# A change to a kernel

A Trainium2 kernel in raw Bass. Each change is traced through the code before it is run; then its result is given, and at the end why.

## The inputs

From the reference program:

~~~python
kernel_name = 'mk_adj_ffn_d1_adj_r2_5b52dc'
~~~

The reference program's inputs, by name, type and shape:

~~~text
x: float32 [64, 128, 128]
adj: int32 [128, 128]
L0_gnn_Wq: float32 [128, 128]
L0_gnn_bq: float32 [128]
L0_gnn_Wk: float32 [128, 128]
L0_gnn_bk: float32 [128]
L0_gnn_Wv: float32 [128, 128]
L0_gnn_bv: float32 [128]
L0_gnn_Wo: float32 [128, 128]
L0_gnn_bo: float32 [128]
L0_gnn_gamma: float32 [128]
L0_gnn_beta: float32 [128]
L0_ffn_Wr: float32 [128, 8]
L0_ffn_W1s: float32 [128, 512]
L0_ffn_b1s: float32 [512]
L0_ffn_W2s: float32 [512, 128]
L0_ffn_b2s: float32 [128]
L0_ffn_W1p: float32 [8, 128, 512]
L0_ffn_b1p: float32 [8, 512]
L0_ffn_W2p: float32 [8, 512, 128]
L0_ffn_b2p: float32 [8, 128]
~~~

## The kernel

This version passes the check below. Parts that the changes do not touch are left out, as marked.

~~~python
from contextlib import ExitStack
import concourse.bass as bass
from concourse import mybir
F32 = mybir.dt.float32
BF16 = mybir.dt.bfloat16
I32 = mybir.dt.int32
U32 = mybir.dt.uint32
ALU = mybir.AluOpType
ACT = mybir.ActivationFunctionType
AX_X = mybir.AxisListType.X
P = 128
EPS = 1e-5
MASKED = -1e30
NOWHERE = 1 << 20
def build_program(nc, x, adj, Wq, bq, Wk, bk, Wv, bv, Wo, bo, gamma, beta,
                  Wr, W1s, b1s, W2s, b2s, W1p, b1p, W2p, b2p, out):
    B = x.shape[0]
    HEADS = 4
    HD = P // HEADS
    E = Wr.shape[1]
    F = W1s.shape[1]
    FC = F // P
    TG = 4
    GROUPS = B // TG
    TOKENS = B * P
    W = TG * P
    ST = 2 * P
    REGION = TOKENS + ST
    TILES = 2 * TOKENS // ST + E
    IDLE_ROW = E * REGION
    SHARED_TILES = TOKENS // ST
    RW = 2 * P + 2
    SCALE = float(HD) ** -0.5
    assert GROUPS % 2 == 0 and TILES % 4 == 0
    slots = nc.dram_tensor("slots", [E * REGION + ST, RW], BF16).ap()
    pairs = nc.dram_tensor("pairs", [2 * TOKENS, P], F32).ap()
    with ExitStack() as ctx:
        def sb(name, shape, dt=F32):
            return ctx.enter_context(nc.sbuf_tensor(name, shape, dt))
        def sem(name):
            return ctx.enter_context(nc.semaphore(name))
        ident = sb("ident", [P, P])
        ident_h = sb("ident_h", [P, P], BF16)
        before = sb("before", [P, P], BF16)
# ... lines 45 to 49 left out
        NB = (E + 1) * FC
# ... lines 51 to 65 left out
        x_all = sb("x_all", [P, B, P])
        xh_all = sb("xh_all", [P, TOKENS], BF16)
        xl_all = sb("xl_all", [P, TOKENS], BF16)
        w1 = sb("w1", [P, (E + 1) * FC * 2, P], BF16)
        w2 = sb("w2", [P, (E + 1) * FC * 2, P], BF16)
        delta = sb("delta", [P, B])
        weight1, weight2 = sb("weight1", [P, B]), sb("weight2", [P, B])
# ... lines 73 to 108 left out
        J = TILES
# ... lines 110 to 113 left out
        tmp88 = sb("tmp88", [P, E, E])
        upto = sb("upto", [P, E])
        jump = sb("jump", [P, E])
        j_i = sb("j_i", [P, J], I32)
        j_f = sb("j_f", [P, J])
        past = sb("past", [P, J, E])
        jumps = sb("jumps", [P, J, E])
        e_f, r_f, r_g = sb("e_f", [P, J]), sb("r_f", [P, J]), sb("r_g", [P, J])
        tile_expert = sb("tile_expert", [P, J], I32)
        tile_row = sb("tile_row", [P, J], I32)
        end_i = sb("end_i", [P, E], I32)
        xg = sb("xg", [P, 8, 2, RW], BF16)
        xg_ids = xg[:, :, :, :].bitcast(U32)
        xgT = sb("xgT", [P, 2, 2, ST], BF16)
        over = k_wide[:, :, :, :, :].rearrange("p q t h m -> p (q t h m)")
        NH = 2 * FC * ST
        hid = over[:, 0:NH].rearrange("p (q c n) -> p q c n", q=2, c=FC)
        hid_h = over[:, NH:2 * NH].bitcast(BF16).rearrange("p (q c n) -> p q c n", q=4, c=FC)
        hid_l = qk[:, :, :].rearrange("p a n -> p (a n)").bitcast(BF16).rearrange("p (q c n) -> p q c n", q=4, c=FC)
        y = w_stage[:, :, :].rearrange("p q (a b d) -> p (q a) b d", a=2, b=2)
        yg = sb("yg", [P, 3, 2, 2 * P])
        part = v1[:, :, :, :, :].rearrange("p q t h d -> p (q t h d)")[:, 0:3 * ST].rearrange(
            "p (q a d) -> p q a d", q=3, a=2)
        res = sb("res", [P, 3, 2, P])
        bank = [ctx.enter_context(nc.psum_tensor(f"bank{n}", [P, 512], F32)) for n in range(4)]
        wide = ctx.enter_context(nc.psum_tensor("wide", [P, 4, 512], F32))
        ps_s = wide[:, 0:2, :].rearrange("p q (h m) -> p q h m", h=HEADS)
        ps_av = wide[:, 2:4, 0:HEADS * (HD + 1)].rearrange("p q (h d) -> p q h d", h=HEADS)
        ps_pT, ps_o, ps_m, ps_n = bank
        ps_logit = ps_o[:, 0:TG * E].rearrange("p (t e) -> p t e", t=TG)
        ps_before = ps_o[:, 64:64 + TG * E].rearrange("p (t e) -> p t e", t=TG)
        ps_total = ps_o[:, 128:128 + E]
        ps_h = wide[:, :, :].rearrange("p b n -> p (b n)").rearrange("p (q c n) -> p q c n", q=2, c=FC)
        ps_y = bank[0][:, 0:ST].rearrange("p (a d) -> p a d", a=2)
        ps_xT = [bank[2][:, 0:ST].bitcast(BF16).rearrange("p (h n) -> p h n", h=2),
                 bank[3][:, 0:ST].bitcast(BF16).rearrange("p (h n) -> p h n", h=2)]
        s_apart = sem("s_apart")
        s_c = sem("s_c")
        s_x = sem("s_x")
        s_kz = [sem("s_kz0"), sem("s_kz1")]
        s_w = [sem("s_w0"), sem("s_w1")]
        s_pool_c = sem("s_pool_c")
        s_cast_c = sem("s_cast_c")
        s_pe_c = sem("s_pe_c")
        s_act_c = sem("s_act_c")
        s_crow = sem("s_crow")
        s_ln = sem("s_ln")
        s_var = [sem(f"s_var{n}") for n in range(3)]
        s_pl = sem("s_pl")
        s_rstd = [sem(f"s_rstd{n}") for n in range(3)]
        s_shift = {0: sem("s_shift0"), 2: sem("s_shift2")}
        s_xn = sem("s_xn")
        s_xT, s_xTc = sem("s_xT"), sem("s_xTc")
        s_q, s_k, s_v = sem("s_q"), sem("s_k"), sem("s_v")
        s_qc, s_kc, s_vc = sem("s_qc"), sem("s_kc"), sem("s_vc")
        s_score, s_max, s_exp = sem("s_score"), sem("s_max"), sem("s_exp")
        s_pT, s_pTc = sem("s_pT"), sem("s_pTc")
        s_av, s_inv, s_attn = sem("s_av"), sem("s_inv"), sem("s_attn")
# ... lines 172 to 177 left out
        s_logit, s_route, s_chosen = sem("s_logit"), sem("s_route"), sem("s_chosen")
        s_before, s_place, s_slot = sem("s_before"), sem("s_place"), sem("s_slot")
        s_id = sem("s_id")
        s_sent = [sem("s_sent0"), sem("s_sent1")]
        s_wh, s_wl = sem("s_wh"), sem("s_wl")
        s_list = sem("s_list")
        s_pad = sem("s_pad")
        s_soft, s_wt = sem("s_soft"), sem("s_wt")
# ... lines 186 to 189 left out
        s_hs = sem("s_hs")
        s_hl = [sem("s_hl0"), sem("s_hl1")]
        s_y, s_yc = sem("s_y"), sem("s_yc")
        s_back = [sem(f"s_back{n}") for n in range(4)]
        s_yg = [sem(f"s_yg{n}") for n in range(3)]
        s_part, s_res = sem("s_part"), sem("s_res")
        s_out = [sem(f"s_out{n}") for n in range(3)]
        UNITS = 2 * (E + 1)
        UNITS_PER_STEP = 3
        STEPS = GROUPS + 5
        LOOP_FROM = 6
        LOOP_TO = GROUPS - 2
        X_PIECES = [0, 1, 2, 4, 8, 12, GROUPS]
        EARLY = 8
        X_FROM, L_FROM, T_END = EARLY, EARLY + TILES, TILES + SHARED_TILES
        L_TILES = SHARED_TILES - EARLY
        BEGIN_AFTER = {STEPS - 4: [0, 1], STEPS - 3: [2, 3], STEPS - 2: [4, 5], STEPS - 1: [6, 7]}
        assert EARLY == 8 and L_FROM % 8 == 0 and L_TILES == 24
        def norms_before(s, order, n):
            lag = {0: -2, 1: 2, 2: 3}
            if isinstance(s, int):
                total = sum(min(max(s - lag[k], 0), GROUPS) for k in range(3))
                return total + [k for k in order if active(s, lag[k])].index(n)
            return (s + 2) + (s - 2) + (s - 3) + order.index(n)
        def apart(eng):
            eng.sem_inc(s_apart, 1)
        def steps(eng, step, tile_step=None):
            def plain(s):
                step(s, lambda k: (s + k) // 2, s % 2)
                for n in BEGIN_AFTER.get(s, ()):
                    if tile_step:
                        tile_step(n, n // 8, n % 8)
            for s in range(-2, LOOP_FROM):
                plain(s)
            with eng.Fori(0, (LOOP_TO - LOOP_FROM) // 2) as i:
                for u in range(2):
                    s = LOOP_FROM + u
                    step(i * 2 + s, lambda k: i + (s + k) // 2, s % 2)
            for s in range(LOOP_TO, STEPS):
                plain(s)
        def tiles(eng, tile_step):
            def plain(lo, hi):
                for n in range(lo, hi):
                    tile_step(n, n // 8, n % 8)
            def loop(lo, hi, unit, kind):
                with eng.Fori(lo // unit, hi // unit) as i:
                    for q in range(unit):
                        tile_step(i * unit + q, i, q, kind)
# ... lines 238 to 242 left out
        def kind_of(n, kind):
            if not isinstance(n, int):
                return kind
            if n < 0 or n >= T_END:
                return None
            return "early" if n < X_FROM else "expert" if n < L_FROM else "shared"
        def active(s, stage):
            return not isinstance(s, int) or 0 <= s - stage < GROUPS
        def later(g, n):
            return not isinstance(g, int) or g >= n
        def graph(s, t, ahead=0):
            k = s * TG + (t + ahead - TG)
            return k if not isinstance(k, int) or 0 <= k < B else None
        block = ctx.enter_context(nc.Block())
        @block.sync
        def _(sp):
            def load_x(piece):
                lo, hi = X_PIECES[piece] * TG, X_PIECES[piece + 1] * TG
                if piece:
                    sp.wait_ge(s_x, piece * 16)
                sp.dma_start(x_all[:, lo:hi, :], x[lo:hi, :, :].rearrange("t p d -> p t d")).then_inc(s_x, 16)
            def load_unit(u):
                e, q = u // 2 - 1, u % 2
# ... lines 266 to 271 left out
                else:
                    src = W1s if e < 0 else W1p[e, :, :]
                sp.dma_start(dst, src).then_inc(s_w[q], 16)
            load_x(0)
            for dst, src in ((w_q, Wq), (w_k, Wk), (w_v, Wv), (w_o, Wo), (w_r, Wr), (adj_i, adj)):
                sp.dma_start(dst[:, :], src).then_inc(s_c, 16)
            for n, src in enumerate((bq, bk, bv)):
                sp.dma_start(bias_rows[NB + n:NB + n + 1, :], src.rearrange("(a p) -> a p", a=1)).then_inc(s_c, 16)
            sp.dma_start(bias_rows[0:E * FC, :], b1p.rearrange("e (c p) -> (e c) p", p=P)).then_inc(s_c, 16)
            sp.dma_start(bias_rows[E * FC:NB, :], b1s.rearrange("(c p) -> c p", p=P)).then_inc(s_c, 16)
            for dst, src in ((bo_row, bo), (gamma_row, gamma), (beta_row, beta), (b2s_row, b2s)):
                sp.dma_start(dst[:, :], src.rearrange("(a d) -> a d", a=1).broadcast_to([P, P])).then_inc(s_c, 16)
            sp.dma_start(b2_rows[:, :, :].rearrange("p e d -> p (e d)"),
                         b2p.rearrange("(a e) d -> a (e d)", a=1).broadcast_to([P, E * P])).then_inc(s_c, 16)
# ... lines 286 to 304 left out
            steps(sp, step)
            sp.wait_ge(s_list, 1)
            for e in range(E):
                end = sp.value_load(end_i[0:1, e:e + 1], min_val=e * REGION, max_val=e * REGION + TOKENS)
# ... lines 309 to 312 left out
            sp.wait_ge(s_pad, 16 * (E + 1))
            sp.wait_ge(s_sent[0], 16 * TG * GROUPS)
            sp.wait_ge(s_sent[1], 16 * TG * GROUPS)
            sp.wait_ge(s_list, 3)
            def load_slots(j, i, q):
                if later(j, 8):
                    sp.wait_ge(s_gT, j - 7)
                    sp.wait_ge(s_back[q % 4], i * 64 + (q // 4 - 1) * 32)
                row = sp.value_load(tile_row[0:1, bass.ds(j, 1)], min_val=0, max_val=IDLE_ROW)
                sp.dma_start(xg[:, q, :, :],
                             slots[bass.ds(row, ST), :].rearrange("(a p) w -> p a w", p=P)).then_inc(s_xg[q], 16)
            for q in range(8):
                load_slots(q, 0, q)
# ... lines 326 to 330 left out
            def load_pairs(j, q):
                sp.dma_start(yg[:, q, :, :], pairs[bass.ds(j * (2 * ST), 2 * ST), :].rearrange(
                    "(a p k) d -> p a (k d)", p=P, k=2)).then_inc(s_yg[q], 16)
            def store(j, q):
                sp.wait_ge(s_res, j + 1)
                sp.dma_start(out[bass.ds(j * 2, 2), :, :].rearrange("a p d -> p a d"),
                             res[:, q, :, :]).then_inc(s_out[q], 16)
            LAST = SHARED_TILES - 5
# ... lines 339 to 351 left out
        def _(gp):
# ... lines 353 to 372 left out
            ORDER = (2, 1, 0)
            def inv_std(n, s, g):
                gp.wait_ge(s_var[n], g + 1)
                apart(gp)
                nc.gpsimd.tensor_scalar(var_eps[:, n, :], meanvar[:, n, :, 1], EPS, None, ALU.add).then_inc(s_pl, 1)
                if later(g, 1):
                    gp.wait_ge((s_xn, s_x1res, s_x2n)[n], g)
                gp.wait_ge(s_pl, norms_before(s, ORDER, n) + 1)
                nc.gpsimd.tensor_tensor(rstd[:, n, :], var_eps[:, n, :], minus_half[:, :],
                                        ALU.pow).then_inc(s_rstd[n], 1)
            def add_beta(g):
                gp.wait_ge(s_xn, g + 1)
                nc.gpsimd.tensor_tensor(x_all[:, bass.ds(g * TG, TG), :], x_all[:, bass.ds(g * TG, TG), :],
                                        beta_row[:, None, :].broadcast_to([P, TG, P]), ALU.add).then_inc(s_xbeta, 1)
            def split_unit(u):
                block_ = (E if u < 2 else u // 2 - 1) * FC * 2
                dst = (w2 if u % 2 else w1)[:, block_:block_ + FC * 2, :].rearrange("p (c h) d -> p c h d", h=2)
                src = w_stage[:, u % 2, :].rearrange("p (c d) -> p c d", c=FC)
                gp.wait_ge(s_w[u % 2], (u // 2 + 1) * 16)
                nc.gpsimd.tensor_copy(dst[:, :, 0, :], src).then_inc(s_wh, 1)
                gp.wait_ge(s_wh, u + 1)
                nc.gpsimd.tensor_tensor(dst[:, :, 1, :], src, dst[:, :, 0, :], ALU.subtract).then_inc(s_wl, 1)
            def send(par, choice, lo, hi):
                for t in range(lo, hi):
                    nc.gpsimd.indirect_dma_start(
                        out=slots[:, :], out_offset=bass.IndirectOffsetOnAxis(ap=slot[:, par, choice, t:t + 1], axis=0),
                        in_=rows[:, par, t, :], in_offset=None).then_inc(s_sent[choice], 16)
            def low_part(g):
                gp.wait_ge(s_xh, g + 1)
                nc.gpsimd.tensor_tensor(xl_all[:, bass.ds(g * W, W)], x2T[:, :], xh_all[:, bass.ds(g * W, W)],
                                        ALU.subtract).then_inc(s_xl, 1)
            def step(s, half, par):
                g, q = s - 5, 1 - par
                if active(s, 5):
                    nc.gpsimd.tensor_copy(row_ids[:, q, :, P], ids[:, bass.ds(g * TG, TG)]).then_inc(s_id, 1)
                    gp.wait_ge(s_slot, g + 1)
                    gp.wait_ge(s_rowl, g + 1)
# ... lines 410 to 437 left out
            def tile_step(n, i, q, kind=None):
                kind2 = kind_of(n - 2, kind)
                if kind2 == "expert":
                    gp.wait_ge(s_yc, n - 1)
                    apart(gp)
                    for a in range(2):
                        nc.gpsimd.indirect_dma_start(
                            out=pairs[:, :],
                            out_offset=bass.IndirectOffsetOnAxis(ap=xg_ids[:, (q - 2) % 8, a, P:P + 1], axis=0),
                            in_=y[:, (q - 2) % 4, a, :], in_offset=None, bounds_check=2 * TOKENS - 1,
                            oob_is_err=False).then_inc(s_back[(q - 2) % 4], 16)
                if kind_of(n, kind) == "shared":
                    gp.wait_ge(s_hs, n * 2 + (2 - 2 * L_FROM))
                    if isinstance(n, int) and n == L_FROM:
                        gp.wait_ge(s_hl[1], n)
                    if later(n, 4):
                        gp.wait_ge(s_y, n - 3)
                    nc.gpsimd.tensor_tensor(hid_l[:, q % 4, 2:4, :], hid[:, q % 2, 2:4, :], hid_h[:, q % 4, 2:4, :],
                                            ALU.subtract).then_inc(s_hl[1], 1)
            tiles(gp, tile_step)
        @block.scalar
        def _(act):
            def copy(out, in_, **kw):
                return nc.scalar.activation(out, in_, ACT.Identity, **kw)
# ... lines 462 to 466 left out
            def tile_of(n):
                return x_all[:, bass.ds(n, 1), :].rearrange("p a d -> p (a d)")
            def x_normed(g):
                act.wait_ge(s_shift[0], g + 1)
                if later(g, 1):
                    act.wait_ge(s_xT, g)
                for t in range(TG):
                    last = copy(xn[:, t * P:(t + 1) * P], tile_of(g * TG + t), bias=shift[:, 0, t:t + 1],
                                scale=rstd[:, 0, t:t + 1])
                last.then_inc(s_xn, 1)
            def x1_normed(g, par):
                act.wait_ge(s_shift[2], g + 1)
                if later(g, 2):
                    act.wait_ge(s_rowl, g - 1)
                for t in range(TG):
                    last = copy(x2n[:, par, t, :], tile_of(g * TG + t), bias=shift[:, 2, t:t + 1],
                                scale=rstd[:, 2, t:t + 1])
                last.then_inc(s_x2n, 1)
            def copy_xT(g):
                act.wait_ge(s_xT, g + 1)
                copy(xnT[:, :], ps_m[:, :]).then_inc(s_xTc, 1)
            def copy_qk(g, half, par):
                act.wait_ge(s_q, g + 1)
                copy(qT[:, par, :], ps_n[:, :], bias=bq_scaled[:, 0:1], scale=SCALE).then_inc(s_qc, 1)
                act.wait_ge(s_k, g + 1)
                if later(g, 2):
                    act.wait_ge(s_kz[par], half * 64)
                copy(kT[:, par, :], ps_m[:, :], bias=bias_cols[:, NB + 1:NB + 2]).then_inc(s_kc, 1)
            def copy_v(g, par):
                act.wait_ge(s_v, g + 1)
                copy(v1[:, par, :, :, 0:HD],
                     ps_n[:, :].rearrange("p (t h d) -> p t h d", t=TG, h=HEADS)).then_inc(s_vc, 1)
            def exponentials(k, q):
                act.wait_ge(s_max, k + 1)
                for h in range(HEADS):
                    last = nc.scalar.activation(probs[:, q, h, :], ps_s[:, q, h, :], ACT.Exp,
                                                bias=neg_max[:, q, h:h + 1])
                last.then_inc(s_exp, 1)
            def copy_probsT(k, q):
                act.wait_ge(s_pT, k + 1)
                copy(probsT[:, q, :], ps_pT[:, :]).then_inc(s_pTc, 1)
            def copy_attnT(g):
                act.wait_ge(s_oT, g + 1)
                copy(attnT[:, :], ps_m[:, :]).then_inc(s_oTc, 1)
            def row_high(g, par):
                if later(g, 2):
                    act.wait_ge(s_sent[1], (g - 1) * (16 * TG))
                copy(rows[:, par, :, 0:P], x2n[:, par, :, :]).then_inc(s_rowh, 1)
            def copy_x2T(g):
                act.wait_ge(s_x2T, g + 1)
                if later(g, 1):
                    act.wait_ge(s_xl, g)
                    act.wait_ge(s_logit, g)
                copy(x2T[:, :], ps_m[:, :]).then_inc(s_x2Tc, 1)
                copy(xh_all[:, bass.ds(g * W, W)], ps_m[:, :]).then_inc(s_xh, 1)
            def step(s, half, par):
                for t in range(TG):
                    if graph(s, t) is not None:
                        copy_probsT(graph(s, t), t % 2)
                    if t == 0 and active(s, 0):
                        copy_qk(s, half(0), par)
                    if graph(s, t, 2) is not None:
                        exponentials(graph(s, t, 2), t % 2)
                    if t == 0 and active(s, -1):
                        x_normed(s + 1)
                    if t == 1:
                        if active(s, 0):
                            copy_v(s, par)
                        if active(s, 4):
                            row_high(s - 4, par)
                        if active(s, 2):
                            copy_attnT(s - 2)
                    if t == 2:
                        if active(s, 3):
                            x1_normed(s - 3, 1 - par)
                        if active(s, -1):
                            copy_xT(s + 1)
                    if t == 3 and active(s, 3):
                        copy_x2T(s - 3)
            def tile_step(n, i, q, kind=None):
                kind0, kind1 = kind_of(n, kind), kind_of(n + 1, kind)
                par = q % 2
                if isinstance(n, int) and n == X_FROM:
                    act.wait_ge(s_gT, 1)
                    copy(xgT[:, 0, :, :], ps_xT[0]).then_inc(s_gTc, 1)
                if kind1 == "expert" and later(n, X_FROM):
                    j = n - (X_FROM - 1)
                    act.wait_ge(s_gT, j + 1)
                    if later(j, 2):
                        act.wait_ge(s_h, n * 2 - 2)
                    copy(xgT[:, 1 - par, :, :], ps_xT[1 - par]).then_inc(s_gTc, 1)
                if kind0 is None:
                    return
                if kind0 == "expert":
                    e = act.value_load(tile_expert[0:1, bass.ds(n - X_FROM, 1)], min_val=0, max_val=E - 1)
                for c in range(FC):
                    if c % 2 == 0:
                        act.wait_ge(s_h, n * 2 + (c // 2 + 1))
                        if later(n, 2):
                            act.wait_ge(s_hl[c // 2], n - 1)
                    col = bass.ds(e * FC + c, 1) if kind0 == "expert" else slice(E * FC + c, E * FC + c + 1)
                    nc.scalar.activation(hid[:, par, c, :], ps_h[:, par, c, :], ACT.Gelu,
                                         bias=bias_cols[:, col]).then_inc(s_hid, 1)
                if kind0 == "shared":
                    for b in range(2):
                        act.wait_ge(s_hid, n * 4 + (2 * b + 2))
                        if b == 0:
                            act.wait_ge(s_y, n - 3)
                        copy(hid_h[:, q % 4, 2 * b:2 * b + 2, :], hid[:, par, 2 * b:2 * b + 2, :]).then_inc(s_hs, 1)
            steps(act, step, tile_step)
            act.wait_ge(s_list, 3)
            nc.scalar.activation(weight2[:, :], delta[:, :], ACT.Exp).then_inc(s_soft, 1)
            tiles(act, tile_step)
        @block.vector
        def _(dve):
            dve.wait_ge(s_c, 16 * 16)
            dve.wait_ge(s_pool_c, 15)
            nc.vector.tensor_copy(ident_h[:, :], ident[:, :]).then_inc(s_cast_c, 1)
            nc.vector.tensor_scalar(mask_h[:, :], adj_i[:, :], 0, MASKED, ALU.is_equal, ALU.mult).then_inc(s_cast_c, 1)
# ... lines 586 to 596 left out
            ORDER = (2, 0, 1)
            def statistics(n, s, g, src):
                if later(g, 1):
                    dve.wait_ge(s_rstd[n], g)
                apart(dve)
# ... lines 602 to 608 left out
            def make_shift(n, g):
                dve.wait_ge(s_rstd[n], g + 1)
                nc.vector.scalar_tensor_tensor(shift[:, n, :], meanvar[:, n, :, 0], -1.0, rstd[:, n, :],
                                               ALU.mult, ALU.mult).then_inc(s_shift[n], 1)
            def max_rows(k, q):
                dve.wait_ge(s_score, k + 1)
                if later(k, 2):
                    dve.wait_ge(s_exp, k - 1)
                nc.vector.tensor_reduce(neg_max[:, q, :], ps_s[:, q, :, :], AX_X, ALU.max,
                                        negate=True).then_inc(s_max, 1)
            def normalise(k, par, t):
                dve.wait_ge(s_av, k + 1)
                nc.vector.reciprocal(inv_sum[:, t % 2, :], ps_av[:, t % 2, :, HD]).then_inc(s_inv, 1)
                dve.wait_ge(s_inv, k + 1)
                nc.vector.tensor_tensor(attn[:, par, t, :].rearrange("p (h d) -> p h d", h=HEADS),
                                        ps_av[:, t % 2, :, 0:HD],
                                        inv_sum[:, t % 2, :].unsqueeze(2).broadcast_to([P, HEADS, HD]),
                                        ALU.mult).then_inc(s_attn, 1)
# ... lines 627 to 629 left out
                def own(ins):
                    k[0] += 1
                    ins.then_inc(s_route, 1)
                    dve.wait_ge(s_route, o + k[0])
# ... lines 634 to 655 left out
            def route_2(g, par):
                o = g * 5
                dve.wait_ge(s_before, g + 1)
                nc.vector.tensor_tensor(place[:, :, :], ps_before, base[:, par, None, :].broadcast_to([P, TG, E]),
                                        ALU.add).then_inc(s_place, 1)
                nc.vector.tensor_tensor(base[:, 1 - par, :], ps_total, base[:, par, :], ALU.add).then_inc(s_place, 1)
                dve.wait_ge(s_place, o + 2)
                nc.vector.tensor_tensor(placed[:, 0, :, :], place[:, :, :], hot1[:, :, :], ALU.mult).then_inc(s_place, 1)
                nc.vector.tensor_tensor(placed[:, 1, :, :], place[:, :, :], hot2[:, :, :], ALU.mult).then_inc(s_place, 1)
                dve.wait_ge(s_place, o + 4)
                nc.vector.tensor_reduce(slot_f[:, :, :], placed[:, :, :, :], AX_X, ALU.add).then_inc(s_place, 1)
                dve.wait_ge(s_place, o + 5)
                if later(g, 2):
                    dve.wait_ge(s_sent[1], (g - 1) * (16 * TG))
                nc.vector.tensor_copy(slot[:, par, :, :], slot_f[:, :, :]).then_inc(s_slot, 1)
            def tile_of(n):
                return x_all[:, bass.ds(n, 1), :].rearrange("p a d -> p (a d)")
            def x_statistics(s, g):
                piece = max(n for n in range(len(X_PIECES) - 1) if not isinstance(g, int) or X_PIECES[n] <= g)
                dve.wait_ge(s_x, 16 * (piece + 1))
                statistics(0, s, g, lambda t: tile_of(g * TG + t))
            def projection(s, g):
                dve.wait_ge(s_proj, g + 1)
                if later(g, 1):
                    dve.wait_ge(s_scaled, g)
                nc.vector.tensor_tensor(proj[:, :, :], ps_n[:, :].rearrange("p (t d) -> p t d", t=TG),
                                        c_row[:, None, :].broadcast_to([P, TG, P]), ALU.add).then_inc(s_projc, 1)
                dve.wait_ge(s_projc, g + 1)
                statistics(1, s, g, lambda t: proj[:, t, :])
            def residual(s, g):
                dve.wait_ge(s_var[1], g + 1)
                if later(g, 1):
                    dve.wait_ge(s_x1res, g)
                for t in range(TG):
# ... lines 690 to 701 left out
            def row_low(g, par):
                dve.wait_ge(s_rowh, g + 1)
                nc.vector.tensor_tensor(rows[:, par, :, P:2 * P], x2n[:, par, :, :], rows[:, par, :, 0:P],
                                        ALU.subtract).then_inc(s_rowl, 1)
            def step(s, half, par):
                for t in range(TG):
                    if graph(s, t, -1) is not None:
                        normalise(graph(s, t, -1), par if t == 0 else 1 - par, (t - 1) % TG)
                    if graph(s, t, 2) is not None:
                        max_rows(graph(s, t, 2), t % 2)
                    if t == 0:
                        if active(s, -1):
                            make_shift(0, s + 1)
                        if active(s, 3):
                            residual(s, s - 3)
                    if t == 1 and active(s, 4):
                        route_1(s - 4)
                    if t == 2:
                        if active(s, 3):
                            make_shift(2, s - 3)
                        if active(s, 4):
                            row_low(s - 4, par)
                        if active(s, -2):
                            x_statistics(s, s + 2)
                    if t == 3:
                        if active(s, 4):
                            route_2(s - 4, par)
                        if active(s, 2):
                            projection(s, s - 2)
            def tile_step(n, i, q, kind=None):
                kind0, kind2 = kind_of(n, kind), kind_of(n - 2, kind)
                par = q % 2
                for b in range(2):
                    half_ = slice(2 * b, 2 * b + 2)
                    if kind0 in ("early", "expert"):
                        dve.wait_ge(s_hid, n * 4 + (2 * b + 2))
                        if b == 0 and later(n, 4):
                            dve.wait_ge(s_y, n - 3)
                        nc.vector.tensor_copy(hid_h[:, q % 4, half_, :], hid[:, par, half_, :]).then_inc(s_hh, 1)
                    if kind0 in ("early", "expert") or (kind0 == "shared" and b == 0):
                        if kind0 == "shared":
                            dve.wait_ge(s_hs, n * 2 + (b + 1 - 2 * L_FROM))
                        else:
                            dve.wait_ge(s_hh, n * 2 + (b + 1))
                        nc.vector.tensor_tensor(hid_l[:, q % 4, half_, :], hid[:, par, half_, :],
                                                hid_h[:, q % 4, half_, :],
                                                ALU.subtract).then_inc(s_hl[b], 1)
                if kind2 == "expert":
                    j = n - (2 + X_FROM)
                    e = dve.value_load(tile_expert[0:1, bass.ds(j, 1)], min_val=0, max_val=E - 1)
                    dve.wait_ge(s_y, n - 1)
                    if later(j, 4):
                        dve.wait_ge(s_back[(q - 2) % 4], i * 64 + ((q - 2 - X_FROM) // 4) * 32)
                    nc.vector.tensor_tensor(y[:, (q - 2) % 4, :, :], ps_y,
                                            b2_rows[:, bass.ds(e, 1), :].broadcast_to([P, 2, P]),
                                            ALU.add).then_inc(s_yc, 1)
                elif kind2:
                    tile = n - 2 if kind2 == "early" else n - (2 + TILES)
                    dve.wait_ge(s_y, n - 1)
                    nc.vector.tensor_tensor(x_all[:, bass.ds(tile * 2, 2), :], ps_y,
                                            x_all[:, bass.ds(tile * 2, 2), :], ALU.add).then_inc(s_yc, 1)
                if isinstance(n, int):
                    ready = {T_END - 4: (24, 25), T_END - 3: (26,), T_END - 2: (27, 28), T_END - 1: (29,),
                             T_END: (30,), T_END + 1: (31,)}
                    for j in ready.get(n, ()):
                        finish(j, j // 3, j % 3)
                elif kind == "shared":
                    first_i = (L_FROM + 4) // 4
                    for u in ((0, 1), (2,), (3, 4), (5,))[q]:
                        finish(i * 6 + (u - 6 * first_i), i * 2 + (u // 3 - 2 * first_i), u % 3)
            def finish(j, third, q):
                dve.wait_ge(s_yg[q], third * 16 + 16)
                dve.wait_ge(s_yc, j + 1 if isinstance(j, int) and j < EARLY else j + (TILES + 1))
                for a in range(2):
                    last = nc.vector.scalar_tensor_tensor(part[:, q, a, :], yg[:, q, a, 0:P],
                                                          weight1[:, bass.ds(j * 2 + a, 1)], tile_of(j * 2 + a),
                                                          ALU.mult, ALU.add)
                last.then_inc(s_part, 1)
                dve.wait_ge(s_part, j + 1)
                if later(third, 1):
                    dve.wait_ge(s_out[q], third * 16)
                for a in range(2):
                    last = nc.vector.scalar_tensor_tensor(res[:, q, a, :], yg[:, q, a, P:2 * P],
                                                          weight2[:, bass.ds(j * 2 + a, 1)], part[:, q, a, :],
                                                          ALU.mult, ALU.add)
                last.then_inc(s_res, 1)
            steps(dve, step, tile_step)
            k = [0]
            def own(ins):
                k[0] += 1
                ins.then_inc(s_wt, 1)
                dve.wait_ge(s_wt, k[0])
            end = base[:, GROUPS % 2, :]
            nc.vector.tensor_copy(end_i[:, :], end).then_inc(s_list, 1)
            own(nc.vector.tensor_tensor(count[:, :], end, region_start[:, :], ALU.subtract))
            own(nc.vector.tensor_scalar(ntile_i[:, :], count[:, :], ST / 2 - 0.5, 1.0 / ST, ALU.add, ALU.mult))
            own(nc.vector.tensor_copy(ntile[:, :], ntile_i[:, :]))
            own(nc.vector.tensor_tensor(tmp88[:, :, :], tri[:, :, :], ntile[:, None, :].broadcast_to([P, E, E]),
                                        ALU.mult))
            own(nc.vector.tensor_reduce(upto[:, :], tmp88[:, :, :], AX_X, ALU.add))
            own(nc.vector.tensor_scalar(jump[:, :], ntile[:, :], -float(ST), float(REGION), ALU.mult, ALU.add))
            own(nc.vector.tensor_tensor(past[:, :, :], j_f[:, :].unsqueeze(2).broadcast_to([P, J, E]),
                                        upto[:, None, :].broadcast_to([P, J, E]), ALU.is_ge))
# ... lines 805 to 807 left out
            own(nc.vector.tensor_reduce(r_f[:, :], jumps[:, :, :], AX_X, ALU.add))
            own(nc.vector.scalar_tensor_tensor(r_g[:, :], j_f[:, :], float(ST), r_f[:, :], ALU.mult, ALU.add))
            nc.vector.tensor_scalar(tile_expert[:, :], e_f[:, :], float(E - 1), None, ALU.min).then_inc(s_list, 1)
            nc.vector.tensor_scalar(tile_row[:, :], r_g[:, :], float(IDLE_ROW), None, ALU.min).then_inc(s_list, 1)
            dve.wait_ge(s_soft, 1)
            own(nc.vector.tensor_scalar(weight1[:, :], weight2[:, :], 1.0, None, ALU.add))
            own(nc.vector.reciprocal(weight1[:, :], weight1[:, :]))
            own(nc.vector.tensor_tensor(weight2[:, :], weight2[:, :], weight1[:, :], ALU.mult))
            dve.wait_ge(s_list, 3)
            tiles(dve, tile_step)
        @block.tensor
        def _(pe):
            pe.wait_ge(s_c, 16 * 16)
            pe.wait_ge(s_pool_c, 15)
            nc.tensor.transpose(ps_m[:, 0:NB + 3], bias_rows[:, :], ident[0:NB + 3, 0:NB + 3]).then_inc(s_pe_c, 1)
            pe.wait_ge(s_cast_c, 8)
            nc.tensor.matmul(ps_n[:, 0:P], bv_wide[:, :], w_o[:, :], start=True, stop=True).then_inc(s_pe_c, 1)
            pe.wait_ge(s_crow, 1)
            M_USERS = [(s_kc, 0), (s_oTc, 2), (s_xTc, -1), (s_xh, 3)]
            N_USERS = [(s_qc, 0), (s_vc, 0), (s_projc, 2)]
# ... lines 828 to 838 left out
            def transpose_x(s):
                g = s + 1
                pe.wait_ge(s_xn, g + 1)
                wait_free(M_USERS, s, 2)
                for t in range(TG):
                    last = nc.tensor.transpose(ps_m[:, t * P:(t + 1) * P], xn[:, t * P:(t + 1) * P], ident[:, :])
                last.then_inc(s_xT, 1)
            def project_qk(s):
                pe.wait_ge(s_xTc, s + 1)
                wait_free(N_USERS, s, 0)
                nc.tensor.matmul(ps_n[:, :], w_q[:, :], xnT[:, :], start=True, stop=True).then_inc(s_q, 1)
                wait_free(M_USERS, s, 0)
                nc.tensor.matmul(ps_m[:, :], w_k[:, :], xnT[:, :], start=True, stop=True).then_inc(s_k, 1)
            def project_v(s):
                wait_free(N_USERS, s, 1)
                for t in range(TG):
                    last = nc.tensor.matmul(ps_n[:, t * P:(t + 1) * P], xnT[:, t * P:(t + 1) * P], w_v[:, :],
                                            start=True, stop=True)
                last.then_inc(s_v, 1)
            def scores(k, half, par, t, q):
                if t == 0:
                    pe.wait_ge(s_kz[par], half * 64 + 64)
                if later(k, 2):
                    pe.wait_ge(s_exp, k - 1)
                nc.tensor.matmul(ps_s[:, q, :, :], ident_h[:, :], mask_h[:, None, :].broadcast_to([P, HEADS, P]),
                                 start=True, stop=False)
                nc.tensor.matmul(ps_s[:, q, :, :], qT[:, par, t * P:(t + 1) * P], k_wide[:, par, t, :, :],
                                 start=False, stop=True).then_inc(s_score, 1)
            def transpose_probs(k, q):
                pe.wait_ge(s_exp, k + 1)
                if later(k, 1):
                    pe.wait_ge(s_pTc, k)
                for h in range(HEADS):
                    last = nc.tensor.transpose(ps_pT[:, h * P:(h + 1) * P], probs[:, q, h, :], ident[:, :])
                last.then_inc(s_pT, 1)
            def attend(k, g, par, t):
                pe.wait_ge(s_pTc, k + 1)
                if t == 0:
                    pe.wait_ge(s_vc, g + 1)
                if later(k, 2):
                    pe.wait_ge(s_attn, k - 1)
                for h in range(HEADS):
                    last = nc.tensor.matmul(ps_av[:, t % 2, h, :], probsT[:, t % 2, h * P:(h + 1) * P],
                                            v1[:, par, t, h, :], start=True, stop=True)
                last.then_inc(s_av, 1)
            def transpose_attn(s, par):
                pe.wait_ge(s_attn, s * TG - TG)
                wait_free(M_USERS, s, 1)
                for t in range(TG):
                    last = nc.tensor.transpose(ps_m[:, t * P:(t + 1) * P], attn[:, par, t, :], ident[:, :])
                last.then_inc(s_oT, 1)
            def project_out(s):
                pe.wait_ge(s_oTc, s - 1)
                wait_free(N_USERS, s, 2)
                for t in range(TG):
                    last = nc.tensor.matmul(ps_n[:, t * P:(t + 1) * P], attnT[:, t * P:(t + 1) * P], w_o[:, :],
                                            start=True, stop=True)
                last.then_inc(s_proj, 1)
            def count_before(g):
                pe.wait_ge(s_chosen, g * 2 + 2)
                for t in range(TG):
                    nc.tensor.matmul(ps_before[:, t, :], before[:, :], chosen[:, t, :], start=True, stop=t == 0)
                    for u in range(t):
                        nc.tensor.matmul(ps_before[:, t, :], ones_h[:, :], chosen[:, u, :], start=False,
                                         stop=u == t - 1)
                for t in range(TG):
                    last = nc.tensor.matmul(ps_total, ones_h[:, :], chosen[:, t, :], start=t == 0, stop=t == TG - 1)
                last.then_inc(s_before, 1)
            def transpose_x1(s, par):
                pe.wait_ge(s_x2n, s - 2)
                wait_free(M_USERS, s, 3)
                for t in range(TG):
                    last = nc.tensor.transpose(ps_m[:, t * P:(t + 1) * P], x2n[:, par, t, :], ident[:, :])
                last.then_inc(s_x2T, 1)
            def router(g):
                pe.wait_ge(s_x2Tc, g + 1)
                if later(g, 1):
                    pe.wait_ge(s_place, g * 5)
                for t in range(TG):
                    last = nc.tensor.matmul(ps_logit[:, t, :], x2T[:, t * P:(t + 1) * P], w_r[:, :],
                                            start=True, stop=True)
                last.then_inc(s_logit, 1)
            def step(s, half, par):
                for t in range(TG):
# ... lines 923 to 925 left out
                    if graph(s, t, 2) is not None:
                        if t < 2:
                            scores(graph(s, t, 2), None, 1 - par, t + 2, t % 2)
                        else:
                            scores(graph(s, t, 2), half(0), par, t - 2, t % 2)
                    if t == 0:
# ... lines 932 to 940 left out
                    if t == 2:
                        if active(s, 2):
                            project_out(s)
                        if active(s, -1):
                            transpose_x(s)
                        if active(s, 4):
                            count_before(s - 4)
                    if t == 3 and active(s, 3):
                        transpose_x1(s, 1 - par)
                    if k is not None:
                        attend(k, s - 1, 1 - par, t)
            def slots_T(j, landed, q):
                pe.wait_ge(s_xg[q], landed)
                if later(j, 2):
                    pe.wait_ge(s_gTc, j - 1)
                for hl in range(2):
                    for a in range(2):
                        last = nc.tensor.transpose(ps_xT[q % 2][:, hl, a * P:(a + 1) * P],
                                                   xg[:, q, a, hl * P:(hl + 1) * P], ident_h[:, :])
                last.then_inc(s_gT, 1)
            def shared_w(w, k):
                return w[:, E * FC * 2 + k, :]
            def expert_weights(j):
                e = pe.value_load(tile_expert[0:1, bass.ds(j, 1)], min_val=0, max_val=E - 1)
                def w_at(w, k):
                    return w[:, bass.ds(e * (2 * FC) + k, 1), :].rearrange("p a d -> p (a d)")
                return w_at
            def first_layer(n, par, w_at, hi, lo):
                for c in range(FC):
                    if c % 2 == 0 and later(n, 2):
                        pe.wait_ge(s_hid, n * FC + (c + 2 - 2 * FC))
                    dst = ps_h[:, par, c, :]
                    nc.tensor.matmul(dst, w_at(w1, 2 * c), hi, start=True, stop=False)
                    nc.tensor.matmul(dst, w_at(w1, 2 * c), lo, start=False, stop=False)
                    last = nc.tensor.matmul(dst, w_at(w1, 2 * c + 1), hi, start=False, stop=True)
                    if c % 2:
                        last.then_inc(s_h, 1)
            def second_layer(m, q, w_at):
                if later(m, 1):
                    pe.wait_ge(s_yc, m)
                for a in range(2):
                    dst = ps_y[:, a, :]
                    for c in range(FC):
                        if a == 0 and c % 2 == 0:
                            pe.wait_ge(s_hl[c // 2], m + 1)
                        cols = slice(a * P, (a + 1) * P)
                        nc.tensor.matmul(dst, hid_h[:, q, c, cols], w_at(w2, 2 * c), start=c == 0, stop=False)
                        nc.tensor.matmul(dst, hid_h[:, q, c, cols], w_at(w2, 2 * c + 1), start=False, stop=False)
                        last = nc.tensor.matmul(dst, hid_l[:, q, c, cols], w_at(w2, 2 * c), start=False,
                                                stop=c == FC - 1)
                last.then_inc(s_y, 1)
            def tile_step(n, i, q, kind=None):
                kind0, kind1, kind2 = kind_of(n, kind), kind_of(n + 1, kind), kind_of(n - 2, kind)
                if isinstance(n, int) and n == 0:
                    pe.wait_ge(s_exp, B)
                    pe.wait_ge(s_pTc, B)
                    pe.wait_ge(s_attn, B)
                    pe.wait_ge(s_wl, UNITS)
                    pe.wait_ge(s_xl, EARLY // 2)
                if isinstance(n, int) and n == X_FROM:
                    pe.wait_ge(s_list, 3)
                    pe.wait_ge(s_xh, GROUPS)
                    pe.wait_ge(s_projc, GROUPS)
                    slots_T(0, 16, 0)
                if kind1 == "expert" and later(n, X_FROM):
                    slots_T(n - (X_FROM - 1), i * 16 + ((q + 1) // 8) * 16, (q + 1) % 8)
                if kind0 == "expert":
                    w_at = expert_weights(n - X_FROM)
                    pe.wait_ge(s_gTc, n - (X_FROM - 1))
                    first_layer(n, q % 2, w_at, xgT[:, q % 2, 0, :], xgT[:, q % 2, 1, :])
                elif kind0:
                    if isinstance(n, int) and n == L_FROM:
                        pe.wait_ge(s_xl, GROUPS)
                    tile = n if kind0 == "early" else n - TILES
                    cols = bass.ds(tile * ST, ST)
                    first_layer(n, q % 2, shared_w, xh_all[:, cols], xl_all[:, cols])
                if kind2 == "expert":
                    w_at = expert_weights(n - (X_FROM + 2))
                    second_layer(n - 2, (q - 2) % 4, w_at)
                elif kind2:
                    second_layer(n - 2, (q - 2) % 4, shared_w)
            steps(pe, step, tile_step)
            tiles(pe, tile_step)
NAMES = ["x", "adj", "L0_gnn_Wq", "L0_gnn_bq", "L0_gnn_Wk", "L0_gnn_bk", "L0_gnn_Wv", "L0_gnn_bv", "L0_gnn_Wo",
         "L0_gnn_bo", "L0_gnn_gamma", "L0_gnn_beta", "L0_ffn_Wr", "L0_ffn_W1s", "L0_ffn_b1s", "L0_ffn_W2s",
         "L0_ffn_b2s", "L0_ffn_W1p", "L0_ffn_b1p", "L0_ffn_W2p", "L0_ffn_b2p"]
def kernel(**inputs):
    import numpy as np
    import concourse.bacc as bacc
    from concourse.bass_utils import run_bass_kernel_spmd
    nc = bacc.Bacc("TRN2", target_bir_lowering=False, num_devices=1)
    arrays, args = {}, []
    for name in NAMES:
        a = np.ascontiguousarray(inputs[name])
        arrays["in_" + name] = a
        args.append(nc.dram_tensor("in_" + name, a.shape, mybir.dt.from_np(a.dtype), kind="ExternalInput").ap())
    result = nc.dram_tensor("result", arrays["in_x"].shape, F32, kind="ExternalOutput").ap()
    build_program(nc, *args, result)
    return run_bass_kernel_spmd(nc, [arrays], core_ids=[0]).results[0]["result"]
~~~

## The check

Each version is built for the chip and then run in the instruction-level simulator with its race detector on. The run must end, and the outputs must be finite and agree with the reference within bounds. A version can fail by a data race, a semaphore race, a deadlock, NaN or inf, wrong values, a read of memory that it has not written, or a refusal by the build. The simulator fills memory that was never written with NaN and refuses most reads of bytes that still belong to an earlier tile.

## Change 1, to the kernel above

~~~diff
--- before.py
+++ after.py
@@ -135,7 +135,9 @@
         part = v1[:, :, :, :, :].rearrange("p q t h d -> p (q t h d)")[:, 0:3 * ST].rearrange(
             "p (q a d) -> p q a d", q=3, a=2)
         res = sb("res", [P, 3, 2, P])
-        bank = [ctx.enter_context(nc.psum_tensor(f"bank{n}", [P, 512], F32)) for n in range(4)]
+        pair = ctx.enter_context(nc.psum_tensor("pair", [P, 2, 512], F32))
+        bank = [pair[:, 0, :], pair[:, 1, :]]
+        bank += [ctx.enter_context(nc.psum_tensor(f"bank{n}", [P, 512], F32)) for n in (2, 3)]
         wide = ctx.enter_context(nc.psum_tensor("wide", [P, 4, 512], F32))
         ps_s = wide[:, 0:2, :].rearrange("p q (h m) -> p q h m", h=HEADS)
         ps_av = wide[:, 2:4, 0:HEADS * (HD + 1)].rearrange("p q (h d) -> p q h d", h=HEADS)
@@ -144,7 +146,8 @@
         ps_before = ps_o[:, 64:64 + TG * E].rearrange("p (t e) -> p t e", t=TG)
         ps_total = ps_o[:, 128:128 + E]
         ps_h = wide[:, :, :].rearrange("p b n -> p (b n)").rearrange("p (q c n) -> p q c n", q=2, c=FC)
-        ps_y = bank[0][:, 0:ST].rearrange("p (a d) -> p a d", a=2)
+        ps_y = pair[:, :, 0:P]
+        ps_y_early = pair[:, 0, 0:ST].rearrange("p (a d) -> p a d", a=2)
         ps_xT = [bank[2][:, 0:ST].bitcast(BF16).rearrange("p (h n) -> p h n", h=2),
                  bank[3][:, 0:ST].bitcast(BF16).rearrange("p (h n) -> p h n", h=2)]
         s_apart = sem("s_apart")
@@ -546,6 +549,8 @@
             def tile_step(n, i, q, kind=None):
                 kind0, kind1 = kind_of(n, kind), kind_of(n + 1, kind)
                 par = q % 2
+                if kind0 == "expert":
+                    e = act.value_load(tile_expert[0:1, bass.ds(n - X_FROM, 1)], min_val=0, max_val=E - 1)
                 if isinstance(n, int) and n == X_FROM:
                     act.wait_ge(s_gT, 1)
                     copy(xgT[:, 0, :, :], ps_xT[0]).then_inc(s_gTc, 1)
@@ -557,8 +562,6 @@
                     copy(xgT[:, 1 - par, :, :], ps_xT[1 - par]).then_inc(s_gTc, 1)
                 if kind0 is None:
                     return
-                if kind0 == "expert":
-                    e = act.value_load(tile_expert[0:1, bass.ds(n - X_FROM, 1)], min_val=0, max_val=E - 1)
                 for c in range(FC):
                     if c % 2 == 0:
                         act.wait_ge(s_h, n * 2 + (c // 2 + 1))
@@ -731,6 +734,8 @@
             def tile_step(n, i, q, kind=None):
                 kind0, kind2 = kind_of(n, kind), kind_of(n - 2, kind)
                 par = q % 2
+                if kind2 == "expert":
+                    e = dve.value_load(tile_expert[0:1, bass.ds(n - (2 + X_FROM), 1)], min_val=0, max_val=E - 1)
                 for b in range(2):
                     half_ = slice(2 * b, 2 * b + 2)
                     if kind0 in ("early", "expert"):
@@ -748,7 +753,6 @@
                                                 ALU.subtract).then_inc(s_hl[b], 1)
                 if kind2 == "expert":
                     j = n - (2 + X_FROM)
-                    e = dve.value_load(tile_expert[0:1, bass.ds(j, 1)], min_val=0, max_val=E - 1)
                     dve.wait_ge(s_y, n - 1)
                     if later(j, 4):
                         dve.wait_ge(s_back[(q - 2) % 4], i * 64 + ((q - 2 - X_FROM) // 4) * 32)
@@ -758,7 +762,8 @@
                 elif kind2:
                     tile = n - 2 if kind2 == "early" else n - (2 + TILES)
                     dve.wait_ge(s_y, n - 1)
-                    nc.vector.tensor_tensor(x_all[:, bass.ds(tile * 2, 2), :], ps_y,
+                    nc.vector.tensor_tensor(x_all[:, bass.ds(tile * 2, 2), :],
+                                            ps_y_early if kind2 == "early" else ps_y,
                                             x_all[:, bass.ds(tile * 2, 2), :], ALU.add).then_inc(s_yc, 1)
                 if isinstance(n, int):
                     ready = {T_END - 4: (24, 25), T_END - 3: (26,), T_END - 2: (27, 28), T_END - 1: (29,),
@@ -965,6 +970,7 @@
                 def w_at(w, k):
                     return w[:, bass.ds(e * (2 * FC) + k, 1), :].rearrange("p a d -> p (a d)")
                 return w_at
+            weights_of = {}
             def first_layer(n, par, w_at, hi, lo):
                 for c in range(FC):
                     if c % 2 == 0 and later(n, 2):
@@ -976,21 +982,38 @@
                     if c % 2:
                         last.then_inc(s_h, 1)
             def second_layer(m, q, w_at):
-                if later(m, 1):
+                pe.wait_ge(s_yc, m)
+                for c in range(FC):
+                    if c % 2 == 0:
+                        pe.wait_ge(s_hl[c // 2], m + 1)
+                    high, low = w_at(w2, 2 * c), w_at(w2, 2 * c + 1)
+                    for k, (hid_, w) in enumerate(((hid_h, high), (hid_l, high), (hid_h, low))):
+                        for a in range(2):
+                            last = nc.tensor.matmul(ps_y[:, a, :], hid_[:, q, c, a * P:(a + 1) * P], w,
+                                                    start=c == 0 and k == 0, stop=c == FC - 1 and k == 2)
+                last.then_inc(s_y, 1)
+            def second_layer_early(m, q):
+                if m:
                     pe.wait_ge(s_yc, m)
+                pe.wait_ge(s_hl[0], m + 1)
+                pe.wait_ge(s_hl[1], m + 1)
                 for a in range(2):
-                    dst = ps_y[:, a, :]
                     for c in range(FC):
-                        if a == 0 and c % 2 == 0:
-                            pe.wait_ge(s_hl[c // 2], m + 1)
-                        cols = slice(a * P, (a + 1) * P)
-                        nc.tensor.matmul(dst, hid_h[:, q, c, cols], w_at(w2, 2 * c), start=c == 0, stop=False)
-                        nc.tensor.matmul(dst, hid_h[:, q, c, cols], w_at(w2, 2 * c + 1), start=False, stop=False)
-                        last = nc.tensor.matmul(dst, hid_l[:, q, c, cols], w_at(w2, 2 * c), start=False,
-                                                stop=c == FC - 1)
+                        for k, (hid_, w) in enumerate(((hid_h, 2 * c), (hid_l, 2 * c), (hid_h, 2 * c + 1))):
+                            last = nc.tensor.matmul(ps_y_early[:, a, :], hid_[:, q, c, a * P:(a + 1) * P],
+                                                    shared_w(w2, w), start=c == 0 and k == 0,
+                                                    stop=c == FC - 1 and k == 2)
                 last.then_inc(s_y, 1)
             def tile_step(n, i, q, kind=None):
                 kind0, kind1, kind2 = kind_of(n, kind), kind_of(n + 1, kind), kind_of(n - 2, kind)
+                if kind0 == "expert" and isinstance(n, int) and n == X_FROM:
+                    pe.wait_ge(s_list, 3)
+                if kind2 == "expert" and q < 2:
+                    weights_of[q % 2 + 2] = expert_weights(n - (X_FROM + 2))
+                elif kind2 == "expert":
+                    weights_of[q % 2 + 2] = weights_of[q % 2]
+                if kind0 == "expert":
+                    weights_of[q % 2] = expert_weights(n - X_FROM)
                 if isinstance(n, int) and n == 0:
                     pe.wait_ge(s_exp, B)
                     pe.wait_ge(s_pTc, B)
@@ -998,14 +1021,14 @@
                     pe.wait_ge(s_wl, UNITS)
                     pe.wait_ge(s_xl, EARLY // 2)
                 if isinstance(n, int) and n == X_FROM:
-                    pe.wait_ge(s_list, 3)
+                    pe.wait_ge(s_place, GROUPS * 5)
                     pe.wait_ge(s_xh, GROUPS)
                     pe.wait_ge(s_projc, GROUPS)
                     slots_T(0, 16, 0)
                 if kind1 == "expert" and later(n, X_FROM):
                     slots_T(n - (X_FROM - 1), i * 16 + ((q + 1) // 8) * 16, (q + 1) % 8)
                 if kind0 == "expert":
-                    w_at = expert_weights(n - X_FROM)
+                    w_at = weights_of[q % 2]
                     pe.wait_ge(s_gTc, n - (X_FROM - 1))
                     first_layer(n, q % 2, w_at, xgT[:, q % 2, 0, :], xgT[:, q % 2, 1, :])
                 elif kind0:
@@ -1015,8 +1038,9 @@
                     cols = bass.ds(tile * ST, ST)
                     first_layer(n, q % 2, shared_w, xh_all[:, cols], xl_all[:, cols])
                 if kind2 == "expert":
-                    w_at = expert_weights(n - (X_FROM + 2))
-                    second_layer(n - 2, (q - 2) % 4, w_at)
+                    second_layer(n - 2, (q - 2) % 4, weights_of[q % 2 + 2])
+                elif kind2 == "early":
+                    second_layer_early(n - 2, (q - 2) % 4)
                 elif kind2:
                     second_layer(n - 2, (q - 2) % 4, shared_w)
             steps(pe, step, tile_step)
~~~

### Trace

1. Hunks in order.
- PSUM: `pair` [P, 2, 512] replaces bank0 and bank1; `bank[0]` and `bank[1]` become its two halves, and bank2, bank3 stay.
- `ps_y` becomes `pair[:, :, 0:P]`, one half per bank; `ps_y_early` is the old layout, 256 columns of the first half.
- ACT: the `tile_expert` load moves to the top of `tile_step`.
- DVE: the same move, with index `n - (2 + X_FROM)`; the early branch reads `ps_y_early`.
- PE: dictionary `weights_of`; a new `second_layer` with `a` innermost; a new `second_layer_early`.
- PE `tile_step`: the `s_list` wait moves up, weight loads are shared between tiles, and a wait on `s_place` is added at n = X_FROM.

2. PSUM space and operand forms. `pair` takes 2·2 KiB, bank2 and bank3 2 KiB each, `wide` 8 KiB: 16 KiB per partition, all eight banks, as before. Each half of `pair` starts 2 KiB after the other, so `pair[:, 0, :]` and `pair[:, 1, :]` are separate banks. `ps_pT[:, h * P:(h + 1) * P]` and `ps_o[:, 0:TG * E]` still index a [P, 512] view. No shape moves.

3. Accumulation in the new `second_layer`. `ps_h` is 2048 columns split as q=2, c=FC, n=256, so FC=4. For c=0, k=0 the code issues a=0 then a=1, both with start. Do the two open groups clear each other? The Trainium skill's PSUM page says a first matmul clears the bits of its whole 2 KiB bank over the quadrants written. Here a=0 writes bank 0 and a=1 writes bank 1, so each start clears only its own group. Each half receives 12 products, start at (0,0), stop at (3,2). The products are high·high, low·high and high·low, the same three as before, in another order.

4. `second_layer_early` keeps both halves in bank 0. The loop finishes all 12 products of a=0 before a=1 starts; the start at a=1 clears bits, not a=0's data, and a=0 gets no later matmul. Its result stands. It waits on `s_hl[0]` and `s_hl[1]` to m+1 up front. Those increments come from DVE at tile m, two tile steps back, and DVE's work there depends on `s_hid` and older `s_y`, not on this output. No cycle.

5. Does any early output touch bank 1 while routing still uses `ps_o`? Early tiles are n=0..7, their second layers m=0..7 run at n=2..9, and `kind2 == "early"` sends all of them to `second_layer_early`, bank 0. Bank 0's former user `ps_pT` is drained by `pe.wait_ge(s_pTc, B)` at n=0. Meanwhile DVE may read `ps_logit`, `ps_before` or `ps_total` in bank 1: a different bank, no collision. So the early layout is what keeps routing apart.

6. First write of bank 1 as `ps_y`: n=10, m=8, expert. The new wait at n=8 is `pe.wait_ge(s_place, GROUPS * 5)`. `route_2` increments `s_place` for place, base, two placed and slot_f: five per group, matching `o = g * 5`. The final value is 5·GROUPS, reached only after the last reads of `ps_before` and `ps_total`. The last `ps_logit` reader is in `route_1`, which is partly left out; `count_before(g)` waits for `s_chosen`, and `router` already reuses `ps_logit` after `s_place` reaches g·5. The printed order therefore covers the bank. Can this wait hang? `route_2` for the last group runs at s = GROUPS+3 = STEPS-2, inside DVE's `steps`, before anything that needs PE tile 8. At STEPS-1 DVE handles tiles 6 and 7, needing `s_y` 5 and 6, which PE supplies in its own `steps`. It closes.

7. Change of layout between kinds. m=7 is written in bank 0 and read by DVE at n=9 as `ps_y_early`; m=8 waits `s_yc` to 8, which that read increments. At the other end n = L_FROM and L_FROM+1 have `kind2 == "expert"`, and shared follows; both use `ps_y` on PE and DVE. In the shared loop `kind2` is "shared", hence `ps_y` as well. Writer and reader pick the same view on every tile. The dropped `later(m, 1)` matters only at m=0, which now goes to the early function, where `if m:` keeps it; no such m is a loop expression, because the n=2..9 steps are integer steps (n=8 is tested with `isinstance`).

8. A single DVE read across two banks: `ps_y` is [P, 2, 128] with a 512-element step. It is one PSUM tensor input; the other is `b2_rows` or `x_all` in SBUF. The Trainium skill's advanced-details page lists reading several PSUM banks in one instruction as allowed on TRN2. While DVE reads, could PE already write either bank? Second layer m+1 waits `s_yc` ≥ m+1, incremented by that very read. `first_layer` writes `wide`, and `slots_T` writes bank2 and bank3. No overlap.

9. `weights_of` on the first trips. n=8, q=0: kind2 is early, `weights_of[0]` gets tile 0. n=9: `[1]` gets tile 1. n=10, q=2: `[2] = [0]` is taken before `[0]` is overwritten, so second layer m=8 uses tile 0's expert, and `[0]` then gets tile 2. n=11: `[3] = [1]`, tile 1. Correct.

10. Does the loop boundary carry a stale register? Middle trip at n=8i: q=0 reloads `[2]` from `tile_expert[8i-10]`, q=1 reloads `[3]` from 8i-9, and kind0 loads `[0]`, `[1]` with 8i-8 and 8i-7. At q=2 `[2]` takes `[0]`, loaded in the same trip, for n-10 = 8i-8. So nothing from before the loop is consumed inside it. The loop bounds are in the left-out part of `tiles`; the printed `i * 64` and `(q + 1) // 8` fit a unit of 8, and `loop` begins at `lo // unit`, giving q=0 first. Leaving it, a plain step with n a multiple of 8 again has q=0 and reloads. The tail n = L_FROM, L_FROM+1 has q=0, 1 since L_FROM % 8 == 0, reloading the last two expert tiles; indices TILES-2 and TILES-1 are inside J.

11. Moved value loads. ACT waits `s_list` 3 before `tiles`, DVE does too, and PE now waits at n=8 ahead of `expert_weights(0)`. `tile_expert` is written once, under one of the three `s_list` increments, so 3 implies it has landed. Only early tiles run inside `steps`. On ACT and DVE no other value load in `tile_step` stands between the load and its use, so `e` is kept. PE holds at most four such values at once; the register limit is something the Trainium skill does not say, and the number is small.

12. Other waits. `s_hl[c // 2]` is still waited at c=0 and c=2, now before both halves, so a=1 is covered. Buffer reuse of `hid_h`, `hid_l` is gated by `s_y`, still incremented by the last matmul of the tile. That is a=1, after all reads, since matmuls complete in program order per the Trainium skill's TensorE page. Counts of `s_y`, `s_yc` and `s_gTc` per tile are unchanged.

13. Weighing. The riskiest new access is the expert tiles' write of bank 1, formerly only routing's; `pe.wait_ge(s_place, GROUPS * 5)` closes it, with the early layout keeping tiles 0 to 7 out of it. The cached weights hold across the loop edge through the `q < 2` reload. No fault was found; the remainder is the unseen loop bounds and register handling. The forecast is a pass.

Verdict before the run: it passes the check (chance of passing: 88 in 100).

### Result

The version passed the check.

## Why change 1 passed

A near version failed with a data race:

~~~text
PsumBankConflict: PSUM bank conflict (core 0): PE WRITE(pair) and the earlier DVE READ(pair) both use PSUM bank 1, partitions 0-31, and nothing orders them: the earlier instruction is DVE instruction #1080 and engine PE is only synchronized with DVE instructions through #1077.
Prior Instruction I-5550 : DVE TensorTensor out=[dt.float32@base_set+8:[[16, 128], [1, 8]]] in=[dt.float32@pair_set+640:[[1024, 128], [1, 8]], dt.float32@base_set:[[16, 128], [1, 8]]] op=AluOpType.add  update:S[s_place]++1
[cut]
~~~

From that version to this one:

~~~diff
--- before.py
+++ after.py
@@ -148,4 +148,5 @@
         ps_h = wide[:, :, :].rearrange("p b n -> p (b n)").rearrange("p (q c n) -> p q c n", q=2, c=FC)
         ps_y = pair[:, :, 0:P]
+        ps_y_early = pair[:, 0, 0:ST].rearrange("p (a d) -> p a d", a=2)
         ps_xT = [bank[2][:, 0:ST].bitcast(BF16).rearrange("p (h n) -> p h n", h=2),
                  bank[3][:, 0:ST].bitcast(BF16).rearrange("p (h n) -> p h n", h=2)]
@@ -762,5 +763,6 @@
                     tile = n - 2 if kind2 == "early" else n - (2 + TILES)
                     dve.wait_ge(s_y, n - 1)
-                    nc.vector.tensor_tensor(x_all[:, bass.ds(tile * 2, 2), :], ps_y,
+                    nc.vector.tensor_tensor(x_all[:, bass.ds(tile * 2, 2), :],
+                                            ps_y_early if kind2 == "early" else ps_y,
                                             x_all[:, bass.ds(tile * 2, 2), :], ALU.add).then_inc(s_yc, 1)
                 if isinstance(n, int):
@@ -981,15 +983,25 @@
                         last.then_inc(s_h, 1)
             def second_layer(m, q, w_at):
-                if later(m, 1):
-                    pe.wait_ge(s_yc, m)
+                pe.wait_ge(s_yc, m)
                 for c in range(FC):
                     if c % 2 == 0:
                         pe.wait_ge(s_hl[c // 2], m + 1)
                     high, low = w_at(w2, 2 * c), w_at(w2, 2 * c + 1)
-                    parts = [(hid_h, high), (hid_l, high), (hid_h, low)]
-                    for n_, (hid_, w) in enumerate(parts):
+                    for k, (hid_, w) in enumerate(((hid_h, high), (hid_l, high), (hid_h, low))):
                         for a in range(2):
                             last = nc.tensor.matmul(ps_y[:, a, :], hid_[:, q, c, a * P:(a + 1) * P], w,
-                                                    start=c == 0 and n_ == 0, stop=c == FC - 1 and n_ == 2)
+                                                    start=c == 0 and k == 0, stop=c == FC - 1 and k == 2)
+                last.then_inc(s_y, 1)
+            def second_layer_early(m, q):
+                if m:
+                    pe.wait_ge(s_yc, m)
+                pe.wait_ge(s_hl[0], m + 1)
+                pe.wait_ge(s_hl[1], m + 1)
+                for a in range(2):
+                    for c in range(FC):
+                        for k, (hid_, w) in enumerate(((hid_h, 2 * c), (hid_l, 2 * c), (hid_h, 2 * c + 1))):
+                            last = nc.tensor.matmul(ps_y_early[:, a, :], hid_[:, q, c, a * P:(a + 1) * P],
+                                                    shared_w(w2, w), start=c == 0 and k == 0,
+                                                    stop=c == FC - 1 and k == 2)
                 last.then_inc(s_y, 1)
             def tile_step(n, i, q, kind=None):
@@ -1010,4 +1022,5 @@
                     pe.wait_ge(s_xl, EARLY // 2)
                 if isinstance(n, int) and n == X_FROM:
+                    pe.wait_ge(s_place, GROUPS * 5)
                     pe.wait_ge(s_xh, GROUPS)
                     pe.wait_ge(s_projc, GROUPS)
@@ -1027,4 +1040,6 @@
                 if kind2 == "expert":
                     second_layer(n - 2, (q - 2) % 4, weights_of[q % 2 + 2])
+                elif kind2 == "early":
+                    second_layer_early(n - 2, (q - 2) % 4)
                 elif kind2:
                     second_layer(n - 2, (q - 2) % 4, shared_w)
~~~

The easiest place to break is bank 1, the second half of `pair`. `ps_o` lives there with `ps_total` and `ps_before`, and the new `ps_y` reaches it too. PE starts tiles 0 to 3 at STEPS-4 and STEPS-3, while `route_2` for the last group only runs at STEPS-2.

In the near version, early tiles also wrote `ps_y`. Its message names a DVE read at pair+640, which is 512+128, the start of `ps_total`, with output `base_set+8` and an increment of `s_place`: the `base` update in `route_2`. Offset 8 means par 0, so an even group, likely GROUPS-2 at STEPS-3, where tile 2 issues the second layer of tile 0. The PE write is not identified beyond bank 1.

The repair keeps early tiles out of bank 1. `ps_y_early = pair[:, 0, 0:ST]` keeps tiles 0 to 7 in bank 0, finishing one half before starting the other. At n = X_FROM, `pe.wait_ge(s_place, GROUPS * 5)` puts all five `route_2` increments of every group before the first bank-1 output at n = 10. That order already followed from `pe.wait_ge(s_list, 3)` at the same n, which the near version has too: DVE waits for those increments in `route_2` before it reaches its `s_list` instructions.

The deciding rule, that two engines may not use one bank and quadrant unordered, comes from the message and from the Trainium skill's PSUM page.

The trace in hindsight. The forecast was right. Step 5 decided it: early tiles stay in bank 0. Step 6 is true as well, but the wait for `s_list` already gave the order that the wait for GROUPS * 5 gives. The recounts hold: 12 products per half, five `s_place` increments per group, n = 10 for m = 8, and tile indices TILES-2 and TILES-1 at the tail. 

Step 6 leaned on the partly left-out `route_1` for the last `ps_logit` read, step 10 on the left-out bounds in `tiles`, and step 11 left the register limit open. The pass settles these for the build and simulator; a chip was not run.

To carry over. When an output view is widened into a PSUM bank that an earlier phase still reads, find the first tile that writes it and the semaphore value that follows the last read. If tiles start before that value can be reached, check that they use another bank.
